# A change to a kernel

A Trainium2 kernel in raw Bass. Each change is traced through the code before it is run; then its result is given, and at the end why.

## The inputs

From the reference program:

~~~python
kernel_name = 'mk_audio_tower_d1_tok_audfeat512_r4_ddf76b'
~~~

The reference program's inputs, by name, type and shape:

~~~text
x: float32 [128, 750, 64]
L0_tok_w_off: float32 [32, 64, 16]
L0_tok_b_off: float32 [32]
L0_tok_w_def: float32 [128, 64, 16]
L0_tok_b_def: float32 [128]
L0_tok_cls_token: float32 [1, 1, 128]
L0_attn_Wq: float32 [128, 128]
L0_attn_Wk: float32 [128, 128]
L0_attn_Wv: float32 [128, 128]
L0_attn_W1: float32 [16, 256]
L0_attn_b1: float32 [16]
L0_attn_W2: float32 [1, 16]
L0_attn_b2: float32 [1]
L0_ffn_gate_w: float32 [8, 128]
L0_ffn_w1: float32 [8, 128, 128]
L0_ffn_b1: float32 [8, 128]
L0_ffn_w2: float32 [8, 128, 128]
L0_ffn_b2: float32 [8, 128]
L0_ffn_sw1: float32 [128, 128]
L0_ffn_sb1: float32 [128]
L0_ffn_sw2: float32 [128, 128]
L0_ffn_sb2: float32 [128]
~~~

## The kernel

This version passes the check below. Parts that the changes do not touch are left out, as marked.

~~~python
import concourse.bass as bass
from concourse import mybir
from contextlib import ExitStack
B, L, C = 128, 750, 64
K = 16
W = L // K
D = 128
S = W + 1
# ... lines 9 to 14 stand in the diff
BP = NB // 2
GP = GB // 2
WG = WP // 16
NBLK = BP * WG
GBLK = GP * WG
XCOLS = 32 * NBLK
GCOLS = 32 * GBLK
TOK = GCOLS + 2 * W
COLS = NB * S
KP = K // 2
CH = LP // 128
HW = W * NG
# ... lines 27 to 30 left out
OBLK = -(-COLS // 32)
# ... lines 32 to 37 left out
CONSTS = [
    ("ident", [128, 128]), ("wof", [128, KP * 32]), ("selm", [128, 128]), ("base", [128, NBLK * 4]),
    ("boff", [128, 1]), ("rowbase", [128, GBLK]),
    ("lneg", [128, CH]), ("wdef", [128, KP * D]), ("bdef", [128, 1]), ("cls", [128, 1]),
    ("peT", [128, S]), ("center", [128, 128]), ("wq", [128, 128]), ("wk", [128, 128]), ("wvT", [128, 128]),
    ("w1qT", [128, H]), ("w1kT", [128, H]), ("b1h", [128, 1]), ("gwT", [128, E]), ("tri", [128, E * E]),
    ("w1e", [128, 9 * 128]), ("w2e", [128, 9 * 128]), ("fb1", [128, 9]), ("sel", [72, E * 128]), ("b2col", [128, 1]),
    ("b2rep", [72, 128]), ("b2mask", [72, 3]), ("sb2", [128, 1]),
]
NFIRST = 6
# ... lines 48 to 57 stand in the diff
def wait(eng, sem, n):
    if isinstance(n, int) and n <= 0:
        return
    eng.wait_ge(sem, n)
class Chain:
    def __init__(self, eng, sem):
        self.eng, self.sem, self.n = eng, sem, 0
    def __call__(self, ins):
# ... lines 66 to 72 stand in the diff
    with ctx:
        def sb(name, shape, dt=fp32):
            return ctx.enter_context(nc.sbuf_tensor(name, shape, dt))
        def sem(name):
            return ctx.enter_context(nc.semaphore(name))
        TH = sb("TH", [128, S, S])
# ... lines 79 to 100 left out
        xt = sb("xt", [128, NBLK, 4 * C])
# ... lines 102 to 104 left out
        px = sb("px", [128, NBLK, 4])
        nw = [sb(f"nw{p}", [128, NBLK, 4]) for p in range(2)]
        rest = sb("rest", [128, GBLK, 4])
        rr = sb("rr", [128, GBLK, 4])
        e01 = [sb(f"e01{p}", [128, GBLK, 4, 2]) for p in range(2)]
        rowb = sb("rowb", [128, GBLK])
        idx = [sb(f"idx{p}", [128, GBLK * 4], i32) for p in range(2)]
        G = [sb(f"G{p}", [128, GBLK * 4, 2 * C]) for p in range(2)]
        VAL = sb("VAL", [128, WG * 4, C])
        VT = sb("VT", [128, KP, GCOLS + 2 * W])
        PXB = [sb(f"PXB{p}", [128, NG * WP * 8]) for p in range(2)]
        WYB = [sb(f"WYB{p}", [128, WP * 8]) for p in range(2)]
        XN = [sb(f"XN{p}", [128, 2, CH * C]) for p in range(2)]
        HT = [sb(f"HT{p}", [128, CH // 2, NG, HW]) for p in range(2)]
        h0 = [sb(f"h0{p}", [128, NB, S]) for p in range(2)]
        SQHC = sb("SQHC", [128, 2 * COLS])
        SQ = [SQHC[:, 0:COLS], sb("SQ1", [128, COLS])[:, :]]
# ... lines 122 to 127 stand in the diff
        ry = sb("ry", [RT, RN])
        ishift = sb("ishift", [RT, RN], i32)
        diag = [sb(f"diag{i}", [RT, RN, RT]) for i in range(2)]
        Y = sb("Y", [128, NB, S])
        V = sb("V", [128, NB // 2, 128])
        hq = sb("hq", [128, S])
        SC = sb("SC", [S, NB, 64])
        smx = sb("smx", [S, NB])
        ssum = sb("ssum", [S, NB])
        sinv = sb("sinv", [S, NB])
        PT = sb("PT", [128, NB // 2, 2 * S])
        h1 = [sb(f"h1{p}", [128, COLS]) for p in range(2)]
# ... lines 140 to 153 left out
        HS = sb("HS", [128, 32 * OBLK])
        HE = [sb(f"HE{i}", [128, COLS]) for i in range(4)]
        GE = [sb(f"GE{i}", [128, COLS]) for i in range(4)]
        h2 = HS
        OUTS = [sb(f"OUTS{p}", [128, OBLK, 32]) for p in range(2)]
        bank = [ctx.enter_context(nc.psum_tensor(f"bank{i}", [128, 512], fp32)) for i in range(8)]
        bank3b = bank[3][:, :].bitcast(bf16)
        prod = bank[1][:, 0:WG * 2 * C].rearrange("p (k c) -> p k c", c=C)
        awp = bank[1][:, 384:384 + GBLK * 8].rearrange("p (k s) -> p k s", s=2)
        HCB, LNB = (6, 5), (7, 5)
        def cols(t):
# ... lines 165 to 170 stand in the diff
        x_in = [sem(f"x_in{j}") for j in range(BP)]
        gathered = [[sem(f"gathered{p}{j}") for j in range(GP)] for p in range(2)]
        xn_in, px_in, wy_in, out_done = ([sem(f"{n}{p}") for p in range(2)] for n in ("xn_in", "px_in", "wy_in", "out_done"))
        pw_out = sem("pw_out")
        x_turned, off_full, off_ready, ot_full, ot_read, idx_ready, pw_ready, rest_ready, e_ready = (
            sem(n) for n in ("x_turned", "off_full", "off_ready", "ot_full", "ot_read", "idx_ready", "pw_ready", "rest_ready", "e_ready"))
        nw_abs, e_abs = sem("nw_abs"), sem("e_abs")
        g_free, vt_ready, tok_full, h0_ready = (sem(n) for n in ("g_free", "vt_ready", "tok_full", "h0_ready"))
        abs_ready, hat_ready, dense_full, dense_read = (
            sem(n) for n in ("abs_ready", "hat_ready", "dense_full", "dense_read"))
        hc_full, sq_ready, hc_ready, var_full, diag_ready, rstd_full, z_ready = (
            [sem(f"{n}{i}") for i in range(2)] for n in ("hc_full", "sq_ready", "hc_ready", "var_full", "diag_ready", "rstd_full", "z_ready"))
        hqk_full, y_full, y_ready, v_full, v_ready, add_ready, th_ready = (
            sem(n) for n in ("hqk_full", "y_full", "y_ready", "v_full", "v_ready", "add_ready", "th_ready"))
        s_full, sc_ready, exp_ready, p_ready, pt_full, pt_ready, av_full, h1_ready = (
            sem(n) for n in ("s_full", "sc_ready", "exp_ready", "p_ready", "pt_full",
                             "pt_ready", "av_full", "h1_ready"))
        gl_full, lg_ready, gexp_ready, c_ready, ct_full, ct_ready = (
            sem(n) for n in ("gl_full", "lg_ready", "gexp_ready", "c_ready", "ct_full", "ct_ready"))
        up_full, he_ready, cb_full, ge_ready, down_done, yacc_full, h2_ready, outs_ready = (
            sem(n) for n in ("up_full", "he_ready", "cb_full", "ge_ready", "down_done", "yacc_full", "h2_ready",
                             "outs_ready"))
        passed = sem("passed")
        dve_chain, act_chain = sem("dve_chain"), sem("act_chain")
        def load_first(eng, parts):
            for bp in parts:
# ... lines 197 to 202 stand in the diff
                    u = s + AHEAD[name[0]]
                    if name in pieces and 0 <= u < UNITS:
                        pieces[name](u // 2, u % 2)
        block = ctx.enter_context(nc.Block())
        @block.sync
        def _(sp):
            def load_x(m, h):
                u = 2 * m + h
                for bp in range(BP):
                    if not (isinstance(m, int) and u == 0):
                        sp.wait_ge(x_turned, 4 * (u - 1) + bp + 1)
                    src = x[bass.ds(NB * u + 2 * bp, 2), :].rearrange(
                        "b (t w g n) -> g w b t n", t=WG, w=16, g=NG)
                    for g in range(NG):
                        sp.dma_start(xt[32 * g:32 * g + 32, WG * bp:WG * bp + WG, :], src[g]).then_inc(x_in[bp], 16)
            def next_x(m, h):
                if not (isinstance(m, int) and 2 * m + h < 1):
                    load_x(m, h)
            def write_positions(m, h):
                u = 2 * m + h
                sp.wait_ge(pw_ready, u + 1)
                for r, t in ((1, px[:, GBLK:NBLK, :]), (0, nw[h][:, GBLK:NBLK, :])):
# ... lines 225 to 230 stand in the diff
                sp.dma_start(PXB[h][:, :], pw[bass.ds(u, 1), 1].broadcast_to([128, NG * WP * 8])).then_inc(px_in[h], 16)
# ... lines 232 to 243 stand in the diff
                    sp.wait_ge(est_ready, 2 * u + a + 1)
                    dst = est[bass.ds(u, 1), a].rearrange("u g p k -> p (u g) k")
                    sp.dma_start(dst, EST[:, a, :].rearrange("p (g k) -> p g k", k=S)).then_inc(est_out, 16)
                return piece
            def read_estimate(m, h):
                u = 2 * m + h
                src = est[bass.ds(u, 1)].rearrange("u a g (j b) k -> (u a g j) (b k)", j=4)
                sp.wait_ge(est_out, 2 * 16 * (u + 1))
                sp.dma_start(SC[:, :, 0:S], src[0:S, 0:COLS].rearrange("q (b k) -> q b k", k=S)).then_inc(est_in, 16)
            def store(m, h):
                u = 2 * m + h
                sp.wait_ge(outs_ready, u + 1)
                dst = out[bass.ds(COLS * u, 32 * (OBLK - 1)), :].rearrange("(k i) (g j) -> g i k j", i=32, g=4)
                end = out[bass.ds(COLS * u + 32 * (OBLK - 1), OLAST), :].rearrange("i (g j) -> g i j", g=4)
                for g in range(4):
                    sp.dma_start(dst[g], OUTS[h][32 * g:32 * g + 32, 0:OBLK - 1, :]).then_inc(out_done[h], 16)
                    sp.dma_start(end[g], OUTS[h][32 * g:32 * g + OLAST, OBLK - 1, :]).then_inc(out_done[h], 16)
            load_first(sp, (0, 1))
            for name, _s in CONSTS[NFIRST:NFIRST + 1]:
                sp.dma_start(cs[name][:, :], consts[name]).then_inc(lneg_in, 16)
            pieces = {"x0": next_x, "p0": write_positions, "q0": spread_positions, "y0": load_rows, "d9": store,
                      "e0": write_estimate(0), "e1": write_estimate(1), "e2": read_estimate}
            steps("sync", pieces, -3, UNITS + 2)
            for h in range(2):
                sp.wait_ge(out_done[h], 8 * 16 * UNITS // 2)
        @block.gpsimd
        def _(pool):
            for name, _s in CONSTS[1:NFIRST]:
                pool.dma_start(cs[name][:, :], consts[name]).then_inc(first_in, 16)
            pool.dma_start(ident[:, :], consts["ident"]).then_inc(ident_in, 16)
            pool.memset(w2blk[:, :], 0.0).then_inc(zeroed, 1)
            pool.memset(w1pad[:, :, :, :], 0.0).then_inc(zeroed, 1)
            pool.memset(PT[:, :, :], 0.0).then_inc(zeroed, 1)
# ... lines 277 to 288 stand in the diff
                    for k in range(4 * WG):
                        col = 4 * WG * bp + k
                        pool.indirect_dma_start(
                            out=G[h][:, col, :], out_offset=None, in_=x.rearrange("b (l c) -> (b l) c", c=C),
                            in_offset=bass.IndirectOffsetOnAxis(ap=idx[h][:, col:col + 1], axis=0),
                        ).then_inc(gathered[h][bp], 16)
            for u in range(UNITS):
                gathers(u // 2, u % 2)
        @block.scalar
        def _(act):
            chain = Chain(act, act_chain)
            load_first(act, (2, 3))
            def offsets_out(m, h):
                u = 2 * m + h
                wait(act, ot_full, u)
                act.wait_ge(off_full, u + 1)
                act.activation(off4[:, :], bank[0][:, 0:XCOLS], ACT.Identity, bias=cs["boff"][:, 0:1]).then_inc(off_ready, 1)
            def row_hats(m, h):
                u = 2 * m + h
# ... lines 308 to 313 stand in the diff
                act.activation(nw[h][:, :, :], nw[h][:, :, :], ACT.Relu, bias=1.0, scale=-1.0).then_inc(pw_ready, 1)
                for i in range(2):
                    act.activation(e01[h][:, :, :, i], rest[:, :, :], ACT.Abs, bias=float(i)).then_inc(e_abs, 1)
                act.wait_ge(e_abs, 2 * u + 2)
                e = e01[h][:, :, :, :].rearrange("p t n s -> p (t n s)")
                act.activation(e, e, ACT.Relu, bias=1.0, scale=-1.0).then_inc(e_ready, 1)
# ... lines 320 to 334 stand in the diff
            def squares(ln):
                def piece(m, h):
                    act.wait_ge(hc_full[ln], 2 * m + h + 1)
                    act.activation(SQ[ln], cols(HCB[ln]), ACT.Square).then_inc(sq_ready[ln], 1)
                    act.activation(HC[ln], cols(HCB[ln]), ACT.Copy).then_inc(hc_ready[ln], 1)
                return piece
            def value_rows(m, h):
                u = 2 * m + h
                act.wait_ge(v_full, u + 1)
                wait(act, av_full, u)
                act.activation(V[:, :, :], bank[7][:, :].rearrange("p (b n) -> p b n", n=128), ACT.Copy).then_inc(v_ready, 1)
            def hidden_tanh(u, half):
                act.wait_ge(add_ready, 2 * u + half + 1)
                q0, q1 = (0, QH) if half == 0 else (QH, S)
                act.activation(TH[:, q0:q1, :], TH[:, q0:q1, :], ACT.Tanh).then_inc(th_ready, 1)
            def m3(m, h):
# ... lines 351 to 353 left out
            def m4(m, h):
                u = 2 * m + h
                hidden_tanh(u, 0)
            def m5(m, h):
                hidden_tanh(2 * m + h, 1)
            def estimates(a):
                def piece(m, h):
                    act.wait_ge(est_full, 2 * (2 * m + h) + a + 1)
                    act.activation(EST[:, a, :], bank[7][:, 0:QG * S], ACT.Copy).then_inc(est_ready, 1)
                return piece
            def m6(m, h):
                act.wait_ge(sc_ready, 2 * m + h + 1)
                for b in range(NB):
# ... lines 367 to 369 left out
            def m7(m, h):
                act.wait_ge(pt_full, 2 * m + h + 1)
                for i in range(2):
                    ins = act.activation(PT[64 * i:64 * i + 64, :, S * i:S * i + S],
                                         bank[5][64 * i:64 * i + 64, 0:NB // 2 * S].rearrange("p (b s) -> p b s", s=S), ACT.Copy)
# ... lines 375 to 378 left out
            def gc(m, h):
# ... lines 380 to 382 left out
            def shared_hidden(m, h):
                u = 2 * m + h
                act.wait_ge(up_full, 9 * u + 1)
                wait(act, outs_ready, u)
                act.activation(HS[:, 0:COLS], cols(2), ACT.Relu, bias=cs["fb1"][:, E:E + 1]).then_inc(he_ready, 1)
            def hidden(e):
                def piece(m, h):
                    u = 2 * m + h
                    act.wait_ge(up_full, 9 * u + e + 2)
# ... lines 392 to 405 stand in the diff
                act.dma_start(cs[name][:, :], consts[name]).then_inc(const_in, 16)
            act.wait_ge(zeroed, 1)
            for b in range(NB):
                act.dma_start(w2blk[H * b:H * b + H, b:b + 1], rows["w2col"]).then_inc(blk_in, 16)
            steps("scalar", pieces, -2, 0)
# ... lines 411 to 417 stand in the diff
            steps("scalar", pieces, 0, UNITS + 2)
        @block.vector
        def _(dve):
            chain = Chain(dve, dve_chain)
            for b in range(8):
                dve.memset(bank[b][:, :], 0.0).then_inc(psum_zeroed, 1)
# ... lines 424 to 428 left out
            def turn_x(bp):
                def piece(m, h):
                    u = 2 * m + h
                    dve.wait_ge(x_in[bp], 16 * NG * (u + 1))
                    if bp == 0:
                        wait(dve, off_full, u)
                    dve.transpose(XT[:, :, 96 * bp:96 * bp + 96].rearrange("p q (t i) -> p t q i", i=32),
                                  xt[:, WG * bp:WG * bp + WG, :].rearrange("p t (q i) -> p t q i", i=32)).then_inc(x_turned, 1)
                return piece
            def stage_a(m, h):
                u = 2 * m + h
                dve.wait_ge(ot_full, u + 1)
                wait(dve, nw_abs, u)
# ... lines 442 to 447 stand in the diff
                chain(dve.tensor_scalar(rr[:, :, :], rr[:, :, :], float(L - 2), ROUND, ALU.min, ALU.add))
                dve.tensor_tensor(idx[h][:, :].rearrange("p (t n) -> p t n", n=4), rr[:, :, :],
                                  rowb[:, :].unsqueeze(2).broadcast_to([128, GBLK, 4]), ALU.add).then_inc(idx_ready, 1)
                wait(dve, e_abs, 2 * u)
                dve.scalar_tensor_tensor(rest[:, :, :], rr[:, :, :], ROUND, pxg, ALU.subtract, ALU.subtract).then_inc(rest_ready, 1)
                dve.wait_ge(idx_ready, u + 1)
                chain(dve.tensor_scalar(rowb[:, :], rowb[:, :], float(NB * LP), None, ALU.add))
            def rstd(ln):
                def piece(m, h):
                    dve.wait_ge(var_full[ln], 2 * m + h + 1)
                    chain(dve.tensor_scalar(var[:, :], bank[LNB[ln]][0:RT, COLS:COLS + RN], EPS, None, ALU.add))
# ... lines 459 to 467 left out
                    dve.tensor_tensor(diag[ln][:, :, :], ident[0:RT, 0:RT].unsqueeze(1).broadcast_to([RT, RN, RT]),
                                      ry[:, :].unsqueeze(2).broadcast_to([RT, RN, RT]), ALU.mult).then_inc(diag_ready[ln], 1)
                return piece
            def normalize(ln):
                def piece(m, h):
# ... lines 473 to 475 left out
                        dve.tensor_tensor(Z2[h][:, :], HC[1], cols(5), ALU.mult).then_inc(z_ready[1], 1)
                    else:
                        dve.tensor_tensor(Z[:, :, 0:S], HC[0].rearrange("p (b s) -> p b s", b=NB),
                                          cols(7).rearrange("p (b s) -> p b s", b=NB), ALU.mult).then_inc(z_ready[0], 1)
                return piece
# ... lines 481 to 491 stand in the diff
                        return awp[:, k0 + a:k0 + b, s:s + 1].broadcast_to([128, b - a, C])
                    first = G[h][:, k0:k0 + 2 * n, 0:C]
                    chain(dve.tensor_tensor(first, first, weight(0, 0, 2 * n), ALU.mult))
                    for part in range(2):
                        a, b = n * part, n * part + n
                        ins = dve.tensor_tensor(prod, G[h][:, k0 + a:k0 + b, C:2 * C], weight(1, a, b), ALU.mult)
                        if part == 0:
                            chain(ins)
                        else:
                            ins.then_inc(g_free, 1)
                            dve.wait_ge(g_free, GP * u + bp + 1)
                        chain(dve.tensor_tensor(VAL[:, a:b, :], G[h][:, k0 + a:k0 + b, 0:C], prod, ALU.add))
                    if bp == 0:
                        wait(dve, tok_full, u)
                    dve.transpose(VT[:, :, 96 * bp:96 * bp + 96].rearrange("p q (t i) -> p t q i", i=32),
                                  VAL[:, :, :].rearrange("p (t n) (c i) -> p t (n c) i", t=WG, i=32)).then_inc(vt_ready, 1)
                return piece
# ... lines 509 to 523 stand in the diff
                got = bank[0][:, 0:GCOLS].rearrange("p (a w i) -> p a i w", a=GP, i=2)
                dst = h0[h][:, 0:GB, 1:S].rearrange("p (a i) w -> p a i w", i=2)
                for a in range(GP):
                    dve.tensor_tensor(dst[:, a], got[:, a, :, 0:W], pe_b[:, 1:S].unsqueeze(1).broadcast_to([128, 2, W]), ALU.add)
                dve.tensor_tensor(h0[h][:, GB:NB, 1:S], bank[0][:, GCOLS:TOK].rearrange("p (b w) -> p b w", b=2),
                                  pe_b[:, 1:S].unsqueeze(1).broadcast_to([128, 2, W]), ALU.add).then_inc(h0_ready, 1)
            def m3(m, h):
                dve.wait_ge(hqk_full, 2 * m + h + 1)
                chain(dve.tensor_scalar(hq[:, :], bank[6][:, 0:S], cs["b1h"][:, 0:1], None, ALU.add))
                pair_sums(0)
            def pair_sums(half):
                q0, q1 = (0, QH) if half == 0 else (QH, S)
                dve.tensor_tensor(TH[:, q0:q1, :], hq[:, q0:q1].unsqueeze(2).broadcast_to([128, q1 - q0, S]),
                                  bank[6][:, S:2 * S].unsqueeze(1).broadcast_to([128, q1 - q0, S]), ALU.add).then_inc(add_ready, 1)
            def m4(m, h):
                pair_sums(1)
            def m6(m, h):
                dve.wait_ge(s_full, 2 * m + h + 1)
                sc = bank[6][0:S, 0:COLS].rearrange("p (b s) -> p b s", b=NB)
# ... lines 543 to 545 left out
            def m7(m, h):
                dve.wait_ge(exp_ready, 2 * m + h + 1)
                chain(dve.reciprocal(sinv[:, :], ssum[:, :]))
                dve.tensor_tensor(SC[:, :, 0:S], SC[:, :, 0:S], sinv[:, :].unsqueeze(2).broadcast_to([S, NB, S]),
                                  ALU.mult).then_inc(p_ready, 1)
            def m8(m, h):
                dve.wait_ge(av_full, 2 * m + h + 1)
                dve.tensor_tensor(h1[h][:, :], cols(5), h0[h][:, :, :].rearrange("p b s -> p (b s)"), ALU.add).then_inc(h1_ready, 1)
            def m12(m, h):
                u = 2 * m + h
                dve.wait_ge(gl_full, u + 1)
                glv = bank[5][0:RT, 0:RN * E].rearrange("p (t e) -> p t e", e=E)
                chain(dve.reduce_max(gmx[:, :], glv, AX.X))
                dve.tensor_tensor(lg[:, :, :], glv, gmx[:, :].unsqueeze(2).broadcast_to([RT, RN, E]),
                                  ALU.subtract).then_inc(lg_ready, 1)
            def m13(m, h):
                other = lg[:, :, :].unsqueeze(2).broadcast_to([RT, RN, E, E])
                own = lg[:, :, :].unsqueeze(3).broadcast_to([RT, RN, E, E])
# ... lines 564 to 566 left out
                chain(dve.tensor_tensor(gtv, gtv, least[:, :].unsqueeze(1).broadcast_to([RT, RN, E * E]), ALU.is_ge))
                chain(dve.reduce_sum(rank[:, :, :], gt[:, :, :, :], AX.X))
            def m14(m, h):
# ... lines 570 to 575 left out
                chain(dve.tensor_tensor(cw[:, :, :], gp[:, :, :], ginv[:, :].unsqueeze(2).broadcast_to([RT, RN, E]), ALU.mult))
                wait(dve, ct_full, 2 * m + h)
                def thrice(t):
                    return t[:, :, :].unsqueeze(2).broadcast_to([RT, RN, 3, E])
# ... lines 580 to 583 left out
            def weighted(e):
                def piece(m, h):
# ... lines 586 to 588 left out
                    wait(dve, down_done, 9 * u + e - (2 if e >= 4 else 3))
                    dve.tensor_tensor(GE[e % 4][:, :], HE[e % 4][:, :], cols(3), ALU.mult).then_inc(ge_ready, 1)
                return piece
            def d8(m, h):
                dve.wait_ge(yacc_full, 2 * m + h + 1)
                dve.scalar_tensor_tensor(h2[:, 0:COLS], cols(4), cs["sb2"][:, 0:1], h1[h][:, :], ALU.add, ALU.add).then_inc(h2_ready, 1)
            def d9(m, h):
                u = 2 * m + h
                dve.wait_ge(h2_ready, u + 1)
                if not (isinstance(m, int) and m == 0):
                    dve.wait_ge(out_done[h], 8 * 16 * m)
                dve.transpose(OUTS[h][:, :, :].rearrange("p k j -> p (k j)"), h2[:, :]).then_inc(outs_ready, 1)
            pieces = {"m1": rstd(0), "m2": normalize(0), "m3": m3, "m4": m4, "r6": m6, "r7": m7, "r8": m8, "r10": rstd(1),
# ... lines 602 to 608 stand in the diff
            dve.tensor_copy(selb[:, :, :].rearrange("p e n -> p (e n)"), cs["sel"][:, :]).then_inc(dve_consts, 1)
            dve.tensor_scalar(pe_b[:, :], cs["peT"][:, :], cs["bdef"][:, 0:1], None, ALU.add).then_inc(dve_consts, 1)
            dve.tensor_tensor(cls_pe[:, :], cs["cls"][:, :], cs["peT"][:, 0:1], ALU.add).then_inc(dve_consts, 1)
            chain(dve.tensor_copy(b2t[0][:, :], cs["b2rep"][:, :]))
            chain(dve.tensor_tensor(b2r, cs["b2rep"][:, :], b2t[0][:, :], ALU.subtract))
            chain(dve.tensor_copy(b2t[1][:, :], b2r))
# ... lines 615 to 617 left out
                ins = dve.scalar_tensor_tensor(b2r if i == 1 else b2s[:, :], b2t[i][:, :], cs["b2mask"][:, i:i + 1], b2r,
                                               ALU.mult, ALU.add)
                if i == 1:
                    chain(ins)
            ins.then_inc(dve_consts, 1)
            dve.wait_ge(dve_consts, 5)
# ... lines 624 to 637 stand in the diff
            def a3(m, h):
                u = 2 * m + h
                if isinstance(m, int) and u < 2:
                    wait(pe, ot_read, u)
                else:
                    pe.wait_ge(h0_ready, u - 1)
                pe.wait_ge(x_turned, 4 * (u + 1))
                for r in range(2):
                    for g in range(4):
                        q = 4 * r + g
                        mm = pe.matmul(bank[0][32 * g:32 * g + 32, 0:XCOLS], wof[:, q, :], XT[:, q, :],
                                       start=(r == 0), stop=(r == 1), skip_group_check=True)
                mm.then_inc(off_full, 1)
            def a4(m, h):
                pe.wait_ge(off_ready, 2 * m + h + 1)
                pe.matmul(bank[0][:, 0:XCOLS], cs["selm"][:, :], off4[:, :], start=True, stop=True).then_inc(ot_full, 1)
# ... lines 654 to 674 stand in the diff
            def centered(ln):
                def piece(m, h):
                    u = 2 * m + h
                    if ln:
                        pe.wait_ge(h1_ready, u + 1)
                        src = h1[h][:, :]
                    else:
                        wait(pe, sc_ready, u)
                        pe.wait_ge(h0_ready, u + 1)
                        src = h0[h][:, :, :].rearrange("p b s -> p (b s)")
                    pe.matmul(cols(HCB[ln]), center[:, :], src, start=True, stop=True).then_inc(hc_full[ln], 1)
                return piece
            def variance(ln):
                def piece(m, h):
# ... lines 689 to 691 left out
                    else:
                        wait(pe, est_ready, 2 * u)
                    pe.wait_ge(sq_ready[ln], u + 1)
                    for t in range(RN):
                        mm = pe.matmul(bank[LNB[ln]][0:RT, COLS + t:COLS + t + 1], SQ[ln][:, RT * t:RT * t + RT], mean1[:, :],
# ... lines 697 to 705 left out
            def values(m, h):
                pe.wait_ge(y_ready, 2 * m + h + 1)
                for b in range(NB // 2):
                    mm = pe.matmul(bank[7][:, 128 * b:128 * b + 128], Z[:, 2 * b:2 * b + 2, :].rearrange("p b s -> p (b s)"),
                                   cs["wvT"][:, :], start=True, stop=True)
                mm.then_inc(v_full, 1)
            def m3(m, h):
                u = 2 * m + h
                pe.wait_ge(z_ready[0], u + 1)
                for qk in range(2):
                    for par in range(2):
                        for g in range(4):
                            mm = pe.matmul(bank[6][32 * g:32 * g + 32, qk * S:qk * S + S], w1pad[:, qk, par, :],
# ... lines 719 to 721 left out
            def m5(m, h):
                u = 2 * m + h
                pe.wait_ge(add_ready, 2 * u + 2)
                for b in range(NB):
                    mm = pe.matmul(bank[6][0:S, S * b:S * b + S], Y[:, b, :], Z[:, b, 0:S], start=True, stop=True)
                mm.then_inc(s_full, 1)
            def estimate(a):
                def piece(m, h):
# ... lines 730 to 735 left out
                    for j in range(4):
                        q0, q1 = QH * a + j, min(QH * a + QH, S)
                        n = len(range(q0, q1, 4))
                        mm = pe.matmul(bank[7][32 * j:32 * j + 32, 0:n * S], w2blk[:, :], TH[:, q0:q1:4, :],
# ... lines 740 to 742 left out
            def m7(m, h):
                pe.wait_ge(p_ready, 2 * m + h + 1)
                wait(pe, lg_ready, 2 * m + h)
                pe.sem_inc(passed, 1)
                for b in range(NB // 2):
                    mm = pe.transpose(bank[5][:, S * b:S * b + S], SC[:, 2 * b:2 * b + 2, :].rearrange("p b s -> p (b s)"),
                                      ident[0:S, 0:S])
                mm.then_inc(pt_full, 1)
            def m8(m, h):
                pe.wait_ge(pt_ready, 2 * m + h + 1)
                for b in range(NB // 2):
                    mm = pe.matmul(bank[5][:, 2 * S * b:2 * S * b + 2 * S], V[:, b, :], PT[:, b, :], start=True, stop=True)
                mm.then_inc(av_full, 1)
            def m12(m, h):
                u = 2 * m + h
                pe.wait_ge(z_ready[1], u + 1)
                for t in range(RN):
                    mm = pe.matmul(bank[5][0:RT, E * t:E * t + E], Z2[h][:, RT * t:RT * t + RT], cs["gwT"][:, :],
                                   start=True, stop=True)
                mm.then_inc(gl_full, 1)
            def gc(m, h):
                u = 2 * m + h
                pe.wait_ge(c_ready, u + 1)
                wait(pe, ge_ready, 8 * u)
# ... lines 767 to 770 left out
            def up(e):
                def piece(m, h):
                    u = 2 * m + h
                    if e == E:
                        wait(pe, he_ready, 9 * u)
# ... lines 776 to 788 left out
            def down(e):
                def piece(m, h):
                    u = 2 * m + h
                    if e == E:
                        pe.wait_ge(he_ready, 9 * u + 1)
                        wait(pe, h2_ready, u)
# ... lines 795 to 797 left out
                              start=(e == E), stop=False).then_inc(down_done, 1)
                return piece
            def d8(m, h):
                pe.matmul(cols(4), b2s[:, :], cT[:, :], start=False, stop=True).then_inc(yacc_full, 1)
            pieces = {"m0": centered(0), "m1": variance(0), "m2": spread_rstd(0), "m3": m3, "m4": values, "m5": m5,
# ... lines 803 to 809 stand in the diff
            pe.wait_ge(ident_in, 16)
            pe.wait_ge(psum_zeroed, 1)
            pe.wait_ge(first_in, 16 * (NFIRST - 1))
            pe.wait_ge(psum_zeroed, 8)
# ... lines 814 to 820 stand in the diff
            pe.matmul(bank[6][:, 0:H], cs["wq"][:, :], cs["w1qT"][:, :], start=True, stop=True).then_inc(setup_psum, 1)
            pe.matmul(bank[7][:, 0:H], cs["wk"][:, :], cs["w1kT"][:, :], start=True, stop=True).then_inc(setup_psum, 1)
            pe.wait_ge(setup_mats, 5)
            steps("tensor", pieces, 0, UNITS + 2)
def kernel(**inputs):
# ... lines 826 to 828 left out
    f = np.float32
    a = {n: np.asarray(v) for n, v in inputs.items()}
    p = np.arange(128)
    def taps(w):
        o = w.shape[0]
        return w.reshape(o, 2, 32, NG, 4).transpose(3, 2, 4, 1, 0).reshape(128, KP * o)
# ... lines 835 to 843 left out
    word = (np.arange(NBLK) % WG)[None, :] * 16 + (i // 2)[:, None]
    base = (word[:, :, None] * K + tap[:, None, :]).astype(f)
    boff1 = np.concatenate([boff, np.zeros(96, f)])[:, None]
    rowbase = ((np.arange(GBLK) // WG * 2)[None, :] + (i % 2)[:, None]) * LP - ROUND
    selm = np.zeros((4, 2, K, NG, 32), f)
    for gg in range(NG):
# ... lines 850 to 854 left out
    xp = np.zeros((B, LP, C), f)
    xp[:, 0:L] = a["x"]
    W1 = a["L0_attn_W1"]
    host = {
        "ident": np.eye(128, dtype=f), "wof": taps(a["L0_tok_w_off"][dydx]), "selm": selm.reshape(128, 128),
        "base": base.reshape(128, NBLK * 4), "boff": boff1, "rowbase": rowbase.astype(f),
        "lneg": -(CH * p[:, None] + np.arange(CH)[None, :]).astype(f), "wdef": taps(a["L0_tok_w_def"]),
        "bdef": a["L0_tok_b_def"][:, None], "cls": a["L0_tok_cls_token"].reshape(128, 1), "peT": pe.T,
        "center": (np.eye(128) - 1.0 / D).astype(f), "wq": a["L0_attn_Wq"], "wk": a["L0_attn_Wk"], "wvT": a["L0_attn_Wv"].T,
        "w1qT": W1[:, :D].T, "w1kT": W1[:, D:].T, "b1h": np.tile(a["L0_attn_b1"], NB)[:, None],
        "gwT": a["L0_ffn_gate_w"].T, "tri": np.broadcast_to(np.tril(np.ones((E, E), f), -1).reshape(1, 64), (128, 64)),
# ... lines 866 to 868 left out
        "b2col": np.broadcast_to(a["L0_attn_b2"], (128, 1)), "b2rep": np.tile(a["L0_ffn_b2"], (9, 1)),
        "b2mask": np.repeat(np.tile(np.eye(3, dtype=f), (3, 1)), E, 0), "sb2": a["L0_ffn_sb2"][:, None],
        "w2col": a["L0_attn_W2"].T, "x": xp.reshape(B, LP * C),
    }
    nc = bacc.Bacc("TRN2", target_bir_lowering=False, num_devices=1)
    arrays, aps = {}, {}
    for name, v in host.items():
        v = np.ascontiguousarray(v)
        arrays[f"in_{name}"] = v
        aps[name] = nc.dram_tensor(f"in_{name}", v.shape, mybir.dt.from_np(v.dtype), kind="ExternalInput").ap()
# ... lines 879 to 884 stand in the diff
~~~

## The check

Each version is built for the chip and then run in the instruction-level simulator with its race detector on. The run must end, and the outputs must be finite and agree with the reference within bounds. A version can fail by a data race, a semaphore race, a deadlock, NaN or inf, wrong values, a read of memory that it has not written, or a refusal by the build. The simulator fills memory that was never written with NaN and refuses most reads of bytes that still belong to an earlier tile. The race detector takes semaphore waits and drains, with what follows from them, as order. Queue order serves between TensorE's matmuls and transposes, except in the row-tile case below; on another engine it does not order a compute instruction's write after an earlier compute instruction's read, whatever the distance. It also counts as data races, when nothing orders them, two engines on one PSUM bank and 32-partition quadrant, reads included; two matmuls from different row tiles of one tiling mode into one bank and quadrant; and two Pool instructions in which different Q7 cores both read or both write the same 16 partitions, the cores being counted from each operand's start partition. A wait on an engine's compute instruction covers its earlier compute instructions. Most reads of SBUF or PSUM bytes last written under another tensor's name are refused, padding included.

## Change 1, to the kernel above

~~~diff
--- before.py
+++ after.py
@@ -9,6 +9,7 @@
 NB = 8
 GB = 6
 UNITS = B // NB
+FULLER = (0, 3, 6, 9, 12)
 LP = 768
 WP = LP // K
 NG = 4
@@ -48,10 +49,9 @@
 AHEAD = {"m": 0, "e": 0, "r": -1, "f": -2, "g": -2, "d": -2, "c": 1, "b": 1, "n": 1, "h": 2, "k": 1, "a": 3, "p": 3, "q": 3,
          "y": 3, "t": 4, "x": 4}
 ORDER = {
-    "tensor": ("n0 fs gc g0 n1 f0 ds m0 f1 m1 r7 d0 g1 f2 r8 m2 g2 f3 m3 r9 g3 m4 d1 r10 m5 f4 m51 d2 g4 f5 m52 r11 g5 n2 "
-               "f6 r12 g6 d3 f7 g7 d4 d5 n3 d6 b3 d7 d8 a3 a4").split(),
-    "scalar": ("gc fs r6 f0 m0 k0 f1 r7 f2 k1 f3 m3 r9 m41 m4 m5 f4 m51 f5 m52 k2 f6 r12 k3 h0 h1 f7 h2 h3 a3 a4").split(),
-    "vector": ("r6 c0 r7 g0 m1 g1 r8 m2 n0 g2 m3 g3 m4 r10 g4 c1 r11 g5 r12 g6 c2 n1 r13 g7 r14 b3 d8 d9 a4 t0 t1 t2 t3").split(),
+    "tensor": ("n0 fs gc g0 n1 f0 ds m0 f1 m1 r7 d0 g1 f2 r8 m2 g2 f3 m3 r9 g3 m4 d1 r10 m5 f4 m51 d2 g4 f5 m52 r11 g5 n2 f6 r12 g6 d3 f7 g7 d4 d5 n3 n4 n5 n6 n7 d6 b3 d7 d8 a3 a4").split(),
+    "scalar": ("gc fs r6 f0 m0 k0 f1 r7 f2 k1 f3 m3 r9 m41 m4 m5 f4 m51 f5 m52 k2 f6 r12 k3 k4 k5 k6 k7 h0 h1 f7 h2 h3 a3 a4").split(),
+    "vector": ("r6 c0 r7 g0 m1 g1 r8 m2 n0 g2 m3 g3 m4 r10 g4 c1 r11 g5 r12 g6 c2 n1 n2 n3 r13 g7 r14 b3 d8 d9 a4 t0 t1 t2 t3").split(),
     "sync": ("x0 y0 e0 e1 e2 p0 d9 q0").split(),
 }
 ORDERS = {}
@@ -66,7 +66,7 @@
         ins.then_inc(self.sem, 1)
         self.n += 1
         self.eng.wait_ge(self.sem, self.n)
-def audio_tower(nc, x, consts, rows, pw, est, out):
+def audio_tower(nc, x, consts, rows, pw, pwx, est, out):
     fp32, bf16, i32 = mybir.dt.float32, mybir.dt.bfloat16, mybir.dt.int32
     ALU, ACT, AX = mybir.AluOpType, mybir.ActivationFunctionType, mybir.AxisListType
     ctx = ExitStack()
@@ -122,6 +122,9 @@
         HC = [SQHC[:, COLS:2 * COLS], sb("HC1", [128, COLS])[:, :]]
         EST = SQHC[:, 0:2 * QG * S].rearrange("p (a n) -> p a n", a=2)
         Z = sb("Z", [128, NB, 64])
+        XNE = sb("XNE", [128, 2, CH * C])
+        PXE = sb("PXE", [128, NG * WP * 8])
+        WYE = sb("WYE", [128, WP * 8])
         Z2 = [sb(f"Z2{p}", [128, COLS]) for p in range(2)]
         var = sb("var", [RT, RN])
         nt_ = sb("nt_", [RT, RN])
@@ -165,6 +168,7 @@
             return bank[t][:, 0:COLS]
         const_in, zeroed, psum_zeroed, setup_psum, setup_mats, dve_consts = (
             sem(n) for n in ("const_in", "zeroed", "psum_zeroed", "setup_psum", "setup_mats", "dve_consts"))
+        pwx_out, xnx_in, pxx_in, wyx_in = (sem(n) for n in ("pwx_out", "xnx_in", "pxx_in", "wyx_in"))
         blk_in, lneg_in = sem("blk_in"), sem("lneg_in")
         ident_in, first_in = sem("ident_in"), sem("first_in")
         est_full, est_ready, est_out, est_in = sem("est_full"), sem("est_ready"), sem("est_out"), sem("est_in")
@@ -197,6 +201,10 @@
                 src = x[bass.ds(2 * bp, 2), :].rearrange("b (t w g n) -> g w b t n", t=WG, w=16, g=NG)
                 for g in range(NG):
                     eng.dma_start(xt[32 * g:32 * g + 32, WG * bp:WG * bp + WG, :], src[g]).then_inc(x_in[bp], 16)
+        def fuller_before(u):
+            return sum(f < u for f in FULLER)
+        def dense_before(u):
+            return 2 * u + 2 * fuller_before(u)
         def steps(engine, pieces, first, last):
             for s in range(first, last):
                 for name in ORDERS.get(s, ORDER)[engine]:
@@ -225,6 +233,12 @@
                     dst = pw[bass.ds(u, 1), r].rearrange("a (g t i n) -> t (a g) i n", g=NG, t=WG, i=32)
                     for wg in range(WG):
                         sp.dma_start(dst[wg], t[:, wg, :]).then_inc(pw_out, 16)
+                if u in FULLER:
+                    v = fuller_before(u)
+                    for r, t in ((1, px[:, GBLK - WG:GBLK, :]), (0, nw[h][:, GBLK - WG:GBLK, :])):
+                        dst = pwx[v:v + 1, r].rearrange("a (g t i n) -> t (a g) i n", g=NG, t=WG, i=32)
+                        for wg in range(WG):
+                            sp.dma_start(dst[wg], t[:, wg, :]).then_inc(pwx_out, 16)
             def spread_positions(m, h):
                 u = 2 * m + h
                 sp.wait_ge(pw_out, 6 * 16 * (u + 1))
@@ -232,12 +246,27 @@
                 wy = pw[bass.ds(u, 1), 0].rearrange("a (g n) -> g a n", g=NG)
                 for g in range(NG):
                     sp.dma_start(WYB[h][32 * g:32 * g + 32, :], wy[g].broadcast_to([32, WP * 8])).then_inc(wy_in[h], 16)
+                if u in FULLER:
+                    v = fuller_before(u)
+                    sp.wait_ge(pwx_out, 6 * 16 * (v + 1))
+                    if v:
+                        sp.wait_ge(dense_read, dense_before(FULLER[v - 1] + 1))
+                    sp.dma_start(PXE[:, :], pwx[v:v + 1, 1].broadcast_to([128, NG * WP * 8])).then_inc(pxx_in, 16)
+                    wy = pwx[v:v + 1, 0].rearrange("a (g n) -> g a n", g=NG)
+                    for g in range(NG):
+                        sp.dma_start(WYE[32 * g:32 * g + 32, :], wy[g].broadcast_to([32, WP * 8])).then_inc(wyx_in, 16)
             def load_rows(m, h):
                 u = 2 * m + h
                 if not (isinstance(m, int) and m == 0):
-                    sp.wait_ge(dense_read, 2 * (u - 1))
+                    sp.wait_ge(dense_read, dense_before(u - 1))
                 sp.dma_start(XN[h][:, :, :], x[bass.ds(NB * u + GB, 2), :].rearrange(
                     "b (p n) -> p b n", p=128)).then_inc(xn_in[h], 16)
+                if u in FULLER:
+                    v = fuller_before(u)
+                    if v:
+                        sp.wait_ge(dense_read, dense_before(FULLER[v - 1] + 1))
+                    sp.dma_start(XNE[:, :, :], x[NB * u + GB - 2:NB * u + GB, :].rearrange(
+                        "b (p n) -> p b n", p=128)).then_inc(xnx_in, 16)
             def write_estimate(a):
                 def piece(m, h):
                     u = 2 * m + h
@@ -277,12 +306,13 @@
             pool.memset(Z[:, :, :], 0.0).then_inc(zeroed, 1)
             pool.memset(SC[:, :, :], 0.0).then_inc(zeroed, 1)
             pool.memset(HS[:, :], 0.0).then_inc(zeroed, 1)
+            pool.memset(VT[:, :, GCOLS - 4:GCOLS], 0.0).then_inc(zeroed, 1)
             pool.memset(spread[:, :], 0.375).then_inc(zeroed, 1)
             pool.memset(mean1[:, :], 1.0 / D).then_inc(zeroed, 1)
             def gathers(m, h):
                 u = 2 * m + h
                 pool.wait_ge(idx_ready, u + 1)
-                for bp in range(GP):
+                for bp in range(GP - 1 if u in FULLER else GP):
                     if not (isinstance(m, int) and m == 0):
                         pool.wait_ge(g_free, GP * u - 5 + bp)
                     pool.sem_inc(passed, 1)
@@ -308,6 +338,7 @@
                 act.wait_ge(ot_read, u + 1)
                 if not (isinstance(m, int) and u < 2):
                     act.wait_ge(pw_out, 6 * 16 * (u - 1))
+                    wait(act, pwx_out, 6 * 16 * fuller_before(u - 1))
                 act.activation(nw[h][:, :, :], offT[:, :, 0:4], ACT.Abs).then_inc(nw_abs, 1)
                 act.wait_ge(nw_abs, u + 1)
                 act.wait_ge(rest_ready, u + 1)
@@ -320,15 +351,24 @@
             def hats(b, half):
                 def distances(m, h):
                     u = 2 * m + h
+                    if b >= 2 and u not in FULLER:
+                        return
+                    n = 2 * (dense_before(u) + b) + half
+                    src, bb = (PXB[h][:, :], b) if b < 2 else (PXE[:, :], b - 2)
                     if b == 0 and half == 0:
                         act.wait_ge(px_in[h], 16 * (m + 1))
-                    wait(act, dense_full, 4 * u + 2 * b + half - 1)
+                    if b == 2 and half == 0:
+                        act.wait_ge(pxx_in, 16 * (fuller_before(u) + 1))
+                    wait(act, dense_full, n - 1)
                     for c in range(CH // 2):
                         act.activation(HT[half][:, c, :, :].rearrange("p g (w n) -> p g w n", n=4),
-                                       PXB[h][:, :].rearrange("p (g w i n) -> p i g w n", g=NG, i=2, n=4)[:, b, :, 0:W, :],
+                                       src.rearrange("p (g w i n) -> p i g w n", g=NG, i=2, n=4)[:, bb, :, 0:W, :],
                                        ACT.Abs, bias=cs["lneg"][:, 3 * half + c:3 * half + c + 1]).then_inc(abs_ready, 1)
                 def values(m, h):
-                    act.wait_ge(abs_ready, 3 * (4 * (2 * m + h) + 2 * b + half + 1))
+                    u = 2 * m + h
+                    if b >= 2 and u not in FULLER:
+                        return
+                    act.wait_ge(abs_ready, 3 * (2 * (dense_before(u) + b) + half + 1))
                     rows_ = HT[half][:, :, :, :].rearrange("p c g n -> p (c g n)")
                     act.activation(rows_, rows_, ACT.Relu, bias=1.0, scale=-1.0).then_inc(hat_ready, 1)
                 return distances, values
@@ -392,14 +432,15 @@
                     wait(act, ge_ready, 8 * u + e - 3)
                     act.activation(HE[e % 4][:, :], cols(2), ACT.Relu, bias=cs["fb1"][:, e:e + 1]).then_inc(he_ready, 1)
                 return piece
-            act.wait_ge(zeroed, 8)
+            act.wait_ge(zeroed, 9)
             act.activation(tables[:, :], mean1[:, :], ACT.Copy)
             act.wait_ge(psum_zeroed, 1)
             act.wait_ge(lneg_in, 16)
             pieces = {"m0": squares(0), "m3": m3, "m41": value_rows, "m4": m4, "m5": m5, "m51": estimates(0), "m52": estimates(1),
                       "r6": m6, "r7": m7, "r9": squares(1), "r12": m12,
                       "gc": gc, "fs": shared_hidden, "a3": offsets_out, "a4": row_hats}
-            pieces.update({f"{'hk'[b]}{2 * half + i}": hats(b, half)[i] for b in range(2) for half in range(2) for i in range(2)})
+            pieces.update({f"{'hkkk'[b]}{4 * max(b - 1, 0) + 2 * half + i}": hats(b, half)[i]
+                           for b in range(4) for half in range(2) for i in range(2)})
             pieces.update({f"f{e}": hidden(e) for e in range(E)})
             steps("scalar", pieces, -3, -2)
             for name, _s in CONSTS[NFIRST + 1:]:
@@ -411,7 +452,7 @@
             act.wait_ge(psum_zeroed, 8)
             act.wait_ge(setup_psum, 3)
             act.activation(scoreB[:, :], bank[5][:, 0:128], ACT.Copy, scale=float(D) ** -0.5).then_inc(setup_mats, 1)
-            act.wait_ge(zeroed, 8)
+            act.wait_ge(zeroed, 9)
             for qk in range(2):
                 for par in range(2):
                     act.activation(w1pad[:, qk, par, H * par:H * par + H], bank[6 + qk][:, 0:H], ACT.Copy).then_inc(setup_mats, 1)
@@ -442,6 +483,7 @@
                 dve.transpose(offT[:, :, :].rearrange("p t r -> p (t r)"), bank[0][:, 0:XCOLS]).then_inc(ot_read, 1)
                 dve.wait_ge(ot_read, u + 1)
                 wait(dve, pw_out, 6 * 16 * u)
+                wait(dve, pwx_out, 6 * 16 * fuller_before(u))
                 chain(dve.tensor_tensor(px[:, :, :], offT[:, :, 4:8], base, ALU.add))
                 pxg = px[:, 0:GBLK, :]
                 chain(dve.tensor_scalar(rr[:, :, :], pxg, -0.5, 0.0, ALU.add, ALU.max))
@@ -481,11 +523,14 @@
             def combine(bp):
                 def piece(m, h):
                     u = 2 * m + h
+                    if bp == GP - 1 and u in FULLER:
+                        return
                     if bp == 0:
                         dve.wait_ge(e_ready, u + 1)
                         chain(dve.tensor_tensor(awp.rearrange("p (t n) s -> p t n s", n=4), e01[h][:, :, :, :],
                                                 nw[h][:, 0:GBLK, :].unsqueeze(3).broadcast_to([128, GBLK, 4, 2]), ALU.mult))
-                    dve.wait_ge(gathered[h][bp], 16 * 4 * WG * (m + 1))
+                    skipped = sum(f <= u and f % 2 == h for f in FULLER) if bp == GP - 1 else 0
+                    dve.wait_ge(gathered[h][bp], 16 * 4 * WG * (m + 1 - skipped))
                     k0 = 4 * WG * bp
                     n = 2 * WG
                     def weight(s, a, b):
@@ -509,15 +554,27 @@
             def dense_out(b):
                 def piece(m, h):
                     u = 2 * m + h
-                    dve.wait_ge(dense_full, 4 * u + 2 * b + 2)
-                    dve.wait_ge(wy_in[h], 16 * NG * (m + 1))
+                    if b >= 2 and u not in FULLER:
+                        return
+                    dve.wait_ge(dense_full, 2 * (dense_before(u) + b + 1))
+                    got = bank[0][:, 0:2 * HW].rearrange("p (c w n) -> p c n w", c=2, n=4)
+                    if b < 2:
+                        dve.wait_ge(wy_in[h], 16 * NG * (m + 1))
+                        dst = VT[:, :, GCOLS + W * b:GCOLS + W * b + W].rearrange("p (n c) w -> p c n w", c=2)
+                        src = WYB[h][:, :]
+                    else:
+                        dve.wait_ge(wyx_in, 16 * NG * (fuller_before(u) + 1))
+                        dst = VT[:, :, GCOLS - 96:GCOLS].rearrange("p (n c) (w i) -> p c n i w", c=2, i=2)[:, :, :, b - 2, 0:W]
+                        src = WYE[:, :]
                     wait(dve, tok_full, u)
-                    dst = VT[:, :, GCOLS + W * b:GCOLS + W * b + W].rearrange("p (n c) w -> p c n w", c=2)
-                    got = bank[0][:, 0:2 * HW].rearrange("p (c w n) -> p c n w", c=2, n=4)
-                    wy = WYB[h][:, :].rearrange("p (w i n) -> p i n w", i=2, n=4)[:, b, :, 0:W]
+                    wy = src.rearrange("p (w i n) -> p i n w", i=2, n=4)[:, b % 2, :, 0:W]
                     for c in range(2):
                         ins = dve.tensor_tensor(dst[:, c], got[:, c], wy, ALU.mult)
                     ins.then_inc(dense_read, 1)
+                    if b == 3:
+                        dve.wait_ge(dense_read, dense_before(u + 1))
+                        dve.sem_inc(g_free, 1)
+                        dve.sem_inc(vt_ready, 1)
                 return piece
             def b3(m, h):
                 dve.wait_ge(tok_full, 2 * m + h + 1)
@@ -602,7 +659,7 @@
                       "r11": normalize(1), "r12": m12, "r13": m13, "r14": m14, "d8": d8, "d9": d9, "b3": b3, "a4": stage_a}
             pieces.update({f"t{j}": turn_x(j) for j in range(BP)})
             pieces.update({f"c{j}": combine(j) for j in range(GP)})
-            pieces.update({f"n{b}": dense_out(b) for b in range(2)})
+            pieces.update({f"n{b}": dense_out(b) for b in range(4)})
             pieces.update({f"g{e}": weighted(e) for e in range(E)})
             steps("vector", pieces, -4, -1)
             dve.wait_ge(const_in, 16 * (len(CONSTS) - NFIRST - 1))
@@ -624,14 +681,14 @@
             chain(dve.tensor_scalar(least[:, :], cs["tri"][0:RT, :], -TINY, TINY, ALU.mult, ALU.add))
             for p in range(2):
                 chain(dve.tensor_copy(h0[p][:, :, 0:1], cls_pe[:, :].unsqueeze(1).broadcast_to([128, NB, 1])))
-            dve.wait_ge(zeroed, 8)
+            dve.wait_ge(zeroed, 9)
             steps("vector", pieces, -1, UNITS + 2)
         @block.tensor
         def _(pe):
             def b3(m, h):
                 u = 2 * m + h
                 pe.wait_ge(vt_ready, GP * (u + 1))
-                pe.wait_ge(dense_read, 2 * (u + 1))
+                pe.wait_ge(dense_read, dense_before(u + 1))
                 for q in range(KP):
                     mm = pe.matmul(bank[0][:, 0:TOK], wdef[:, q, :], VT[:, q, :], start=(q == 0), stop=(q == KP - 1))
                 mm.then_inc(tok_full, 1)
@@ -654,21 +711,27 @@
             def dense(b, half):
                 def piece(m, h):
                     u = 2 * m + h
+                    if b >= 2 and u not in FULLER:
+                        return
+                    rows_, bb = (XN[h], b) if b < 2 else (XNE, b - 2)
                     if half == 0:
-                        if b == 1:
-                            pe.wait_ge(dense_read, 2 * u + 1)
-                        elif isinstance(m, int) and u >= UNITS - 1:
+                        if b:
+                            pe.wait_ge(dense_read, dense_before(u) + b)
+                        elif u >= UNITS - 1:
                             pe.wait_ge(h0_ready, u)
                         else:
                             pe.wait_ge(ot_read, u + 2)
-                        pe.wait_ge(xn_in[h], 16 * (m + 1))
-                    pe.wait_ge(hat_ready, 4 * u + 2 * b + half + 1)
+                        if b < 2:
+                            pe.wait_ge(xn_in[h], 16 * (m + 1))
+                        else:
+                            pe.wait_ge(xnx_in, 16 * (fuller_before(u) + 1))
+                    pe.wait_ge(hat_ready, 2 * (dense_before(u) + b) + half + 1)
                     for c in range(2):
                         for k in range(CH // 2):
                             ch = CH // 2 * half + k
                             for g in range(NG):
                                 mm = pe.matmul(bank[0][32 * g:32 * g + 32, HW * c:HW * c + HW],
-                                               XN[h][:, b, C * ch + 32 * c:C * ch + 32 * c + 32], HT[half][:, k, g, :],
+                                               rows_[:, bb, C * ch + 32 * c:C * ch + 32 * c + 32], HT[half][:, k, g, :],
                                                start=(c == 0 and ch == 0), stop=(ch == CH - 1), skip_group_check=True)
                     mm.then_inc(dense_full, 1)
                 return piece
@@ -803,7 +866,7 @@
                       "m51": estimate(0), "m52": estimate(1), "r7": m7, "r8": m8, "r9": centered(1), "r10": variance(1),
                       "r11": spread_rstd(1), "r12": m12,
                       "gc": gc, "fs": up(E), "ds": down(E), "d8": d8, "b3": b3, "a3": a3, "a4": a4}
-            pieces.update({f"n{2 * b + half}": dense(b, half) for b in range(2) for half in range(2)})
+            pieces.update({f"n{2 * b + half}": dense(b, half) for b in range(4) for half in range(2)})
             pieces.update({f"f{e}": up(e) for e in range(E)})
             pieces.update({f"g{e}": spread_weights(e) for e in range(E)})
             pieces.update({f"d{e}": down(e) for e in range(E)})
@@ -814,7 +877,7 @@
             steps("tensor", pieces, -3, 0)
             pe.wait_ge(blk_in, 16 * NB)
             pe.wait_ge(const_in, 16 * (len(CONSTS) - NFIRST - 1))
-            pe.wait_ge(zeroed, 8)
+            pe.wait_ge(zeroed, 9)
             pe.wait_ge(psum_zeroed, 8)
             pe.wait_ge(dve_consts, 5)
             pe.matmul(bank[5][:, 0:128], cs["wq"][:, :], cs["wk"][:, :], start=True, stop=True).then_inc(setup_psum, 1)
@@ -879,6 +942,7 @@
     out = nc.dram_tensor("out_0", (B * S, D), mybir.dt.float32, kind="ExternalOutput").ap()
     pw = nc.dram_tensor("pw", (UNITS, 2, NG * WP * 8), mybir.dt.float32, kind="Internal").ap()
     est = nc.dram_tensor("est", (UNITS, 2, QG, 128, S), mybir.dt.float32, kind="Internal").ap()
-    audio_tower(nc, aps["x"], aps, aps, pw, est, out)
+    pwx = nc.dram_tensor("pwx", (len(FULLER), 2, NG * WP * 8), mybir.dt.float32, kind="Internal").ap()
+    audio_tower(nc, aps["x"], aps, aps, pw, pwx, est, out)
     r = run_bass_kernel_spmd(nc, [arrays], core_ids=[0])
     return r.results[0]["out_0"].reshape(B, S, D)
~~~

### Trace

1. Hunks in order.
- `FULLER = (0, 3, 6, 9, 12)`: the units whose third gathered pair (items 4, 5) becomes dense.
- `ORDER`: tensor gains `n4 n5 n6 n7`, scalar gains `k4 k5 k6 k7`, vector gains `n2 n3`.
- Signature: `pwx`, a DRAM scratch tensor.
- Buffers `XNE`, `PXE`, `WYE`; semaphores `pwx_out`, `xnx_in`, `pxx_in`, `wyx_in`; helpers `fuller_before`, `dense_before`.
- Sync: `pwx` writes and reads, an `XNE` load, new `dense_read` thresholds.
- Pool: memset of `VT[:, :, GCOLS - 4:GCOLS]`; two gathered pairs instead of three in fuller units. `zeroed` waits go from 8 to 9.
- Scalar: a `pwx_out` wait; `hats` for b in 0..3, with new counts and piece names.
- Vector: a `pwx_out` wait; `combine(2)` skipped in fuller units; `dense_out` for b 0..3, with `sem_inc` on `g_free` and `vt_ready`.
- Tensor: `dense` for b 0..3, new thresholds, `b3` threshold.
- Kernel end: allocates `pwx`.

2. Constants. W = 46, S = 47, UNITS = 16, WP = 48, GP = 3, WG = 3, GBLK = 9, GCOLS = 288, TOK = 380, CH = 6, HW = 184. `dense_before(0)` = 0, `dense_before(1)` = 4, `dense_before(2)` = 6, `dense_before(3)` = 8, `dense_before(4)` = 12.

3. `zeroed` count. The memsets are w2blk, w1pad, PT, Z, SC, HS, VT, spread and mean1, which makes 9. Does the new memset order before DVE writes to those VT columns? The vector engine runs s = -4..-2 first, where c and n (AHEAD 1) have u < 0. It passes `dve.wait_ge(zeroed, 9)` before s = -1. PE's `b3` for unit 0 runs in the block before PE's own `zeroed` wait, but it waits on `vt_ready` and `dense_read`, which DVE raises only after that wait. That ordering holds.

4. VT addressing. A gathered pair's column is 96·bp + 2·word + item. The new destination, `VT[:, :, GCOLS - 96:GCOLS]` split `(w i)` with i = b - 2 and w 0..45, writes columns 192..283. The remaining four, 284..287, are the memset ones. All columns that `b3` reads are written.

5. `pwx` layout. Each unit issues 2 × 3 = 6 DMAs, hence `6 * 16 * (v + 1)`. The row holds 4·48·2·4 = 1536 elements as (g, w, i, n), which is how `PXE` and `WYE` are read. Could px or nw be overwritten early? DVE waits `pwx_out` at 96·`fuller_before(u)` before writing px. Scalar waits 96·`fuller_before(u - 1)` before nw[h], whose last user was u - 2. Groups of increments also cannot mix, because the DVE wait precedes the `pw_ready` that releases the next group.

6. Reuse of the single `PXE`, `WYE`, `XNE`. The next fuller unit's load waits `dense_before(FULLER[v - 1] + 1)`; for unit 3 this is `dense_read` >= 4. Each `dense_read` follows `dense_full`, which follows `hat_ready`, so the scalar, PE and DVE reads are all covered.

7. Gather counts. For unit 3 (m = 1, h = 1), `skipped` = 1, so the bp = 2 count would be m + 1 - 1; that unit returns early anyway. Unit 2 (m = 1, h = 0) has skipped = 1 and waits 16·12·1, matching the single gather group of parity 0 so far. `g_free` is 3u+1 and 3u+2 from `c0`, `c1`, then 3u+3 from the `sem_inc` in b = 3, after a `dense_read` wait covering the earlier DVE instructions. The tally is right if `n3` runs to its end.

8. Piece names against `ORDER`. Tensor registers `n{2 * b + half}` for b 0..3: n0..n7, all listed. Vector registers n0..n3, all listed. Scalar registers `f"{'hkkk'[b]}{4 * max(b - 1, 0) + 2 * half + i}"`:
- b = 0: h0..h3.
- b = 1: 4·0 gives k0..k3.
- b = 2: 4·1 gives k4..k7.
- b = 3: 4·2 gives k8..k11.
The scalar list reads "k2 f6 r12 k3 k4 k5 k6 k7 h0 h1 f7 h2 h3 a3 a4". It has no k8, k9, k10 or k11. `steps` walks `ORDERS.get(s, ORDER)[engine]` and calls only listed names. `ORDERS = {}` is printed, and nothing printed fills it. So are the hats of b = 3 ever issued? By these lines they are not.

9. Consequence for unit 0, fuller.
- h0..h3 run at s = -2 (AHEAD 2) and give `hat_ready` 1, 2.
- k0..k3 at s = -1 give 3, 4. k4..k7 give 5, 6. `abs_ready` stands at 18.
- PE at s = -1 runs n0..n5, so `dense_full` reaches 6, and DVE's `n2` takes `dense_read` to 3.
- PE `n6` is dense(3, 0). It waits `dense_read` >= 3, met, then `hat_ready` >= 2·(0 + 3) + 0 + 1 = 7.

10. Could the next unit's hats supply 7? Scalar proceeds at s = -1 to `h0` for unit 1: n = 2·`dense_before(1)` = 8, and it executes `wait(act, dense_full, n - 1)`, needing 7. `dense_full` 7 would come only after `n7`'s predecessor, `n6` itself, finishes. PE waits for scalar and scalar waits for PE. Even past that point, the values piece would wait `abs_ready` >= 3·9 = 27 with only 21 issued.

11. Does any other engine break the ring? `hat_ready` is incremented only in `values` and `dense_full` only in `dense`. DVE's `n3` waits `dense_full` >= 8 and stalls too, so `b3` for unit 0 never gets its third `vt_ready`.

12. Other ways of failing earlier. New SBUF is 3072 + 6144 + 1536 = 10752 bytes per partition; the total cannot be formed because many allocations are left out. The Pool memset starts inside SBUF, the DMAs move fp32 to fp32, and the DVE multiply takes one PSUM and one SBUF input; the Trainium skill's PSUM page allows at most one PSUM tensor input for VectorE. Up to s = -1 no unordered access was found in the new code. Within a unit, bank 0 passes between DVE's reads and PE's next dense group through `dense_read` >= `dense_before(u) + b`.

13. Weighing. Counts, layouts and buffer reuse agree everywhere else. The one fault is certain and does not depend on timing: four scalar pieces are registered as k8..k11 but never listed, so PE blocks at n6 of unit 0 on `hat_ready` 7 while scalar blocks on `dense_full` 7. The forecast is a deadlock in the first fuller unit, before any output is stored.

Verdict before the run: it deadlocks (chance of passing: 3 in 100).

### Result

The version deadlocked.

~~~text
DeadlockException: Deadlock detected!
simulate(): machine quiescent with 48 timeline(s) still parked — deadlock:
  core 0 I-1120: parked on SemWait { wait: SyncWait { sync_type: semaphore, id: 142, ant_name: Some("idx_ready"), wait_mode: sem_ge_imm, wait_value: Some(3), wait_reg: None }, receive_overhead_ns: 8 }
  core 0 I-163: parked on SemWait { wait: SyncWait { sync_type: semaphore, id: 155, ant_name: Some("dense_read"), wait_mode: sem_ge_imm, wait_value: Some(4), wait_reg: None }, receive_overhead_ns: 0 }
  core 0 I-2681: parked on SemWait { wait: SyncWait { sync_type: semaphore, id: 154, ant_name: Some("dense_full"), wait_mode: sem_ge_imm, wait_value: Some(7), wait_reg: None }, receive_overhead_ns: 8 }
  core 0 I-4435: parked on SemWait { wait: SyncWait { sync_type: semaphore, id: 154, ant_name: Some("dense_full"), wait_mode: sem_ge_imm, wait_value: Some(8), wait_reg: None }, receive_overhead_ns: 11 }
[cut]
~~~

## Trying a fix

Steps 8 to 10 found it: `k8` to `k11` are registered for b = 3 but absent from the scalar order, hence the message's `dense_full` 7 (scalar `h0`) and 8 (vector `n3`). PE's own wait lies beyond the cut. The repair lists the four pieces after `k7`, before `h0`.

~~~diff
--- before.py
+++ after.py
@@ -51,5 +51,5 @@
 ORDER = {
     "tensor": ("n0 fs gc g0 n1 f0 ds m0 f1 m1 r7 d0 g1 f2 r8 m2 g2 f3 m3 r9 g3 m4 d1 r10 m5 f4 m51 d2 g4 f5 m52 r11 g5 n2 f6 r12 g6 d3 f7 g7 d4 d5 n3 n4 n5 n6 n7 d6 b3 d7 d8 a3 a4").split(),
-    "scalar": ("gc fs r6 f0 m0 k0 f1 r7 f2 k1 f3 m3 r9 m41 m4 m5 f4 m51 f5 m52 k2 f6 r12 k3 k4 k5 k6 k7 h0 h1 f7 h2 h3 a3 a4").split(),
+    "scalar": ("gc fs r6 f0 m0 k0 f1 r7 f2 k1 f3 m3 r9 m41 m4 m5 f4 m51 f5 m52 k2 f6 r12 k3 k4 k5 k6 k7 k8 k9 k10 k11 h0 h1 f7 h2 h3 a3 a4").split(),
     "vector": ("r6 c0 r7 g0 m1 g1 r8 m2 n0 g2 m3 g3 m4 r10 g4 c1 r11 g5 r12 g6 c2 n1 n2 n3 r13 g7 r14 b3 d8 d9 a4 t0 t1 t2 t3").split(),
     "sync": ("x0 y0 e0 e1 e2 p0 d9 q0").split(),
~~~

For unit 0, `k9` brings `hat_ready` to 7 and `k11` to 8; `k8` needs `dense_full` 5 and `k10` 6, which `n4` and `n5` give. Then `n6`, `n7`, the vector's `n3` and the next `h0` proceed. Steady-state orders show no new cycle, since the pieces that need the scalar's `f7` come late: the vector's `g7` follows `n3`, and PE's `d7` follows `n7`. The remaining risk is a race or wrong values in the b = 3 path or later fuller units, which the deadlock hid; recounted semaphores make that unlikely. Chance of passing: 87 in 100.

The patched version passed the check.

The pass confirms that the four listed pieces were the missing supply, and that no second fault reported by this check lay behind the deadlock. It cures the fault: the hats of b = 3 are now issued, no wait is loosened and no part of the change is given up. The printed lists show no other missing dense piece. The patched version was not run on a chip.

## Why change 1 failed

The rule comes from the code: a semaphore that no reachable instruction raises to the awaited count keeps its waiter. Before the change each registered hat piece, h0..h3 and k0..k3, stood in the scalar list, so each dense group had its hats. A chip would hang too, since the Trainium skill's page on debugging hangs lists unsatisfiable semaphore waits as a cause; not run.

The trace in hindsight. Step 8 decided it, by expanding the name expression to k8..k11 and finding none in the scalar list; steps 9 to 11 carried it to the waits, and they hold. Step 12 left the SBUF total open because many allocations are left out; the failing run had already reached the simulator, so space did not stop the build. The gather counts, `pwx` layout and buffer reuse of steps 4 to 7 were not settled by the failing run; the patched version keeps those lines, adds only the names and passes.

To carry over. When a change registers pieces under generated names and a separate list decides which are issued, expand the name expression for every index and match it against each engine's list, then check that every semaphore target is reachable from the listed pieces.
